# A change to a kernel

A Trainium2 kernel in raw Bass. Each change is traced through the code before it is run; then its result is given, and at the end why.

## The inputs

From the reference program:

~~~python
kernel_name = 'mk_adj_resnorm_d2_adj_r2_de5e19'
_drawn_inputs = setup_inputs
def setup_inputs(seed: int=0):
    np.random.seed(seed)
    _w = jnp.asarray
    def _rec_inputs():
        import jax
        import jax.numpy as jnp
        _gk = jax.random.key(seed)
        x = -9.806e-05 + 1 * jax.random.normal(jax.random.fold_in(_gk, 1), (2048, 64), jnp.float32)
        _a = jax.random.bernoulli(jax.random.fold_in(_gk, 2), 0.000976562, (2048, 2048))
        _af = _a.astype(jnp.float32)
        adj = _af
        return (x, adj)
    x, adj = _rec_inputs()
    def _L0_gnn_setup():
        import jax, jax.numpy as jnp
        import numpy as np
        N, D_IN, D_OUT = (4096, 64, 64)
        MAX_NEIGH = 100
        DECAY = 0.5
        key = jax.random.key(seed)
        k1, k2, k3, k4 = jax.random.split(key, 4)
        stdv = 1.0 / np.sqrt(D_OUT)
        inputs = {'input': jax.random.normal(k1, (N, D_IN), dtype=jnp.float32), 'adj': jax.random.randint(k2, (N, N), 0, 2).astype(jnp.float32), 'weight': jax.random.uniform(k3, (D_IN, D_OUT), minval=-stdv, maxval=stdv, dtype=jnp.float32), 'bias': jax.random.uniform(k4, (D_OUT,), minval=-stdv, maxval=stdv, dtype=jnp.float32)}
        return inputs
    _L0_gnn_all = _L0_gnn_setup()
    _L0_gnn_in = {k: v for k, v in _L0_gnn_all.items() if k in ('weight', 'bias')}
    del _L0_gnn_all
    def _L1_gnn_setup():
        import jax, jax.numpy as jnp
        import numpy as np
        N, D_IN, D_OUT = (8192, 64, 64)
        AVG_DEG = 32.0
        L2_EPS = 1e-12
        key = jax.random.key(seed)
        kx, ka, kw, kb = jax.random.split(key, 4)
        X = jax.random.normal(kx, (N, D_IN), dtype=jnp.float32)
        adj = (jax.random.uniform(ka, (N, N)) < AVG_DEG / N).astype(jnp.float32)
        bound = 1.0 / np.sqrt(2 * D_IN)
        W = jax.random.uniform(kw, (2 * D_IN, D_OUT), dtype=jnp.float32, minval=-bound, maxval=bound)
        b = jax.random.uniform(kb, (D_OUT,), dtype=jnp.float32, minval=-bound, maxval=bound)
        return {'X': X, 'adj': adj, 'W': W, 'b': b}
    _L1_gnn_all = _L1_gnn_setup()
    _L1_gnn_in = {k: v for k, v in _L1_gnn_all.items() if k in ('W', 'b')}
    del _L1_gnn_all
    return {'x': x, 'adj': adj, 'L0_gnn_weight': _L0_gnn_in['weight'], 'L0_gnn_bias': _L0_gnn_in['bias'], 'L1_gnn_W': _L1_gnn_in['W'], 'L1_gnn_b': _L1_gnn_in['b']}
def setup_inputs(seed=0):
    import zlib
    import numpy as np
    out = dict(_drawn_inputs(seed))
    spreads = {}
    factors = {'L1_gnn_b': 3.942}
    for name, (base, spread) in spreads.items():
        noise = np.random.default_rng([zlib.crc32(name.encode()), seed]).standard_normal(out[name].shape)
        drawn = base * np.exp(spread * noise) if base else spread * noise
        out[name] = jnp.asarray(drawn.astype(out[name].dtype))
    for name, factor in factors.items():
        out[name] = (out[name] * factor).astype(out[name].dtype)
    return out
~~~

## The kernel

This version passes the check below. Lines that stand in the diff are not repeated here, as marked.

~~~python
from contextlib import ExitStack
import concourse.bass as bass
from concourse import mybir
P = 128
N, D = 2048, 64
NB = N // P
PARTS = 3
PD = PARTS * D
CH = 512
RT = CH // P
PAIRS = N // (2 * CH)
# ... lines 12 to 23 stand in the diff
F32 = mybir.dt.float32
BF16 = mybir.dt.bfloat16
I16 = mybir.dt.int16
def build(nc, x, adj, w0, b0, w1, b1, out):
    with ExitStack() as ctx:
        def sb(name, shape, dt):
            return ctx.enter_context(nc.sbuf_tensor(name, shape, dt))
        def psum(name, shape, dt):
            return ctx.enter_context(nc.psum_tensor(name, shape, dt))
        def sem(name):
# ... lines 34 to 47 stand in the diff
        rest = sb("rest", [P, P], BF16)
        ident16 = sb("ident16", [P, P], BF16)
        ident32 = sb("ident32", [P, P], F32)
        wd0 = sb("wd0", [P, 2, D], F32)
# ... lines 52 to 95 stand in the diff
        def nth(p, b):
            return p * NB + NB - 1 - b
        x_v = x.rearrange("(t p) d -> p t d", p=P)
        out_v = out.rearrange("(t p) d -> p t d", p=P)
        adj_v = adj.rearrange("(c r p) (q n) -> c q p r n", r=RT, p=P, n=QB * P)
# ... lines 101 to 107 stand in the diff
                        u = p * UNITS + 2 * q + c
                        if u >= RING:
                            v = u - RING
                            old = (v // UNITS, 2 * (NB // QB - 1 - v % UNITS // 2), v % 2)
                            sp.wait_ge(tmp_full, number[("adj", old)] + 1)
                        sp.dma_start(stage[:, u % RING, :, :],
                                     adj_v[2 * p + c, NB // QB - 1 - q]).then_inc(adj_loaded[u % RING], 16)
            for g in range(NB // RT):
                sp.wait_ge(out_ready, g + 1)
                sp.dma_start(out_v[:, g * RT:(g + 1) * RT, :],
                             outs[:, g * RT:(g + 1) * RT, :]).then_inc(stored, 16)
# ... lines 119 to 170 stand in the diff
            def link(ins):
                steps[0] += 1
                ins.then_inc(chain, 1)
                dve.wait_ge(chain, steps[0])
            roots = [0]
            def tmp_bank(f):
# ... lines 177 to 284 stand in the diff
                n = number[f]
                if n >= 2:
                    pe.wait_ge(tmp_read, n - 1)
                return tmp[:, n % 2, :]
            def transpose_adj(i):
                p, bp, c = groups[i]
                u = unit(p, bp, c)
                pe.wait_ge(adj_loaded[u % RING], 16 * (u // RING + 1))
                bank = tmp_bank(("adj", groups[i])).bitcast(BF16)
                halves = stage[:, u % RING, :, :].bitcast(BF16)
                for k in range(2):
                    for r in range(RT):
                        j0 = ((2 * bp + k) % QB) * P
                        last = nc.tensor.transpose(bank[:, k * CH + r * P:k * CH + (r + 1) * P],
                                                   halves[:, r, 2 * j0 + 1:2 * (j0 + P):2], ident16[:, :])
                last.then_inc(tmp_full, 1)
            def count(p, b, c):
                n = nth(p, b)
                i0 = (2 * p + c) * CH
                if n >= 1:
                    pe.wait_ge(w_ready[c], n)
                pe.wait_ge(tmp_read, number[("adj", (p, b // 2, c))] + 1)
                if b < NB - 1:
                    nc.tensor.matmul(cnt[:, c, :], rest[:, :], adjT[:, b + 1, i0:i0 + CH], start=False, stop=False,
                                     skip_group_check=True)
                nc.tensor.matmul(cnt[:, c, :], suffix[:, :], adjT[:, b, i0:i0 + CH], start=(b == NB - 1), stop=True,
                                 skip_group_check=True).then_inc(cnt_done[c], 1)
# ... lines 312 to 395 stand in the diff
    import numpy as _np
    import concourse.bacc as _bacc
    from concourse import mybir as _mybir
    from concourse.bass_utils import run_bass_kernel_spmd as _run
    nc = _bacc.Bacc("TRN2", target_bir_lowering=False, num_devices=1)
    arrays, args = {}, []
    for name in _INS:
        a = _np.ascontiguousarray(inputs[name])
        arrays[f"in_{name}_dram"] = a
        args.append(nc.dram_tensor(f"in_{name}_dram", a.shape, _mybir.dt.from_np(a.dtype), kind="ExternalInput").ap())
    for i, (shape, dtype) in enumerate(_OUTS):
        dt = _mybir.dt.from_np(_np.dtype(dtype))
        args.append(nc.dram_tensor(f"out_{i}_dram", shape, dt, kind="ExternalOutput").ap())
    build(nc, *args)
    r = _run(nc, [arrays], core_ids=[0])
    return r.results[0]["out_0_dram"]
~~~

## The check

Each version is built for the chip and then run in the instruction-level simulator with its race detector on. The run must end, and the outputs must be finite and agree with the reference within bounds. A version can fail by a data race, a semaphore race, a deadlock, NaN or inf, wrong values, a read of memory that it has not written, or a refusal by the build. The simulator fills memory that was never written with NaN and refuses most reads of bytes that still belong to an earlier tile. The race detector takes semaphore waits and drains, with what follows from them, as order. Queue order serves between TensorE's matmuls and transposes, except in the row-tile case below; on another engine it does not order a compute instruction's write after an earlier compute instruction's read, whatever the distance. It also counts as data races, when nothing orders them, two engines on one PSUM bank and 32-partition quadrant, reads included; two matmuls from different row tiles of one tiling mode into one bank and quadrant; and two Pool instructions in which different Q7 cores both read or both write the same 16 partitions, the cores being counted from each operand's start partition. A wait on an engine's compute instruction covers its earlier compute instructions. Most reads of SBUF or PSUM bytes last written under another tensor's name are refused, padding included.

## Change 1, to the kernel above

~~~diff
--- before.py
+++ after.py
@@ -12,12 +12,17 @@
 QB = 4
 UNITS = 2 * NB // QB
 RING = 8
+WRING = 4
+PT = 2 * RT
+SECOND = NB
 TS = 256
 NEIGH = 100
 EXP1 = 128
 LN_EPS = 1e-5
 SS_MIN = 1e-24
 SUP_SCALE = 2.0 ** (127 - NEIGH)
+LAYER1 = [(0, 0), (0, 1), (1, 0), (0, 2), (1, 1), (2, 0), (1, 2), (2, 1), (3, 0), (2, 2), (3, 1), (3, 2)]
+ROOTS = [(g, 1 - step) for g, step in LAYER1 if step < 2]
 ALU = mybir.AluOpType
 ACT = mybir.ActivationFunctionType
 AX_X = mybir.AxisListType.X
@@ -34,14 +39,15 @@
             return ctx.enter_context(nc.semaphore(name))
         stage = sb("stage", [P, RING, RT, QB * P], F32)
         adjT = sb("adjT", [P, NB, N], BF16)
-        wts = sb("wts", [P, 2, 2, CH], BF16)
+        wts = sb("wts", [P, 2, WRING, CH], BF16)
         xs = sb("xs", [P, NB, D], F32)
         xb = sb("xb", [P, NB, D], F32)
         xT = sb("xT", [P, NB // 2, P], F32)
         sup32 = sb("sup32", [P, NB, D], F32)
+        left32 = sb("left32", [P, NB, D], F32)
         sup = sb("sup", [P, NB, PD], BF16)
         x1 = sb("x1", [P, NB, D], F32)
-        x1T = sb("x1T", [P, NB // 2, P], F32)
+        x1T = sb("x1T", [P, PT // 2, P], F32)
         yu = sb("yu", [P, NB, 2, D], F32)
         ysp = sb("ysp", [P, NB, PD + 2], BF16)
         suffix = sb("suffix", [P, P], BF16)
@@ -52,44 +58,56 @@
         wd1 = sb("wd1", [P, 2, 2, D], F32)
         b0row = sb("b0row", [P, D], F32)
         b1row = sb("b1row", [P, D], F32)
-        t0 = sb("t0", [P, RT, D], F32)
-        t1 = sb("t1", [P, RT, D], F32)
-        t2 = sb("t2", [P, RT, D], F32)
-        col = sb("col", [P, 8, RT], F32)
+        t0 = sb("t0", [P, 2 * PT, D], F32)
+        t1 = sb("t1", [P, 2 * PT, D], F32)
+        t2 = sb("t2", [P, 2 * PT, D], F32)
+        var = sb("var", [P, 2, 2 * PT], F32)
+        root = sb("root", [P, 2, 2 * PT], F32)
+        small = sb("small", [P, 4, 2 * PT], F32)
         outs = sb("outs", [P, NB, D], F32)
-        acc = psum("acc", [P, 2 * RT, TS], F32)
+        acc = psum("acc", [P, PT, TS], F32)
         tmp = psum("tmp", [P, 2, CH], F32)
         cnt = psum("cnt", [P, 2, CH], F32)
-        x_loaded = sem("x_loaded")
+        agg = [cnt[:, :, :].rearrange("p b (h n) -> p (b h) n", h=2), acc[:, 0:RT, :], acc[:, RT:PT, :],
+               tmp[:, :, :].rearrange("p b (h n) -> p (b h) n", h=2)]
+        x_loaded = [sem(f"x_loaded{h}") for h in range(2)]
+        w0_loaded = sem("w0_loaded")
         par_loaded = sem("par_loaded")
         adj_loaded = [sem(f"adj_loaded{i}") for i in range(RING)]
+        wd_zeroed = sem("wd_zeroed")
         zeroed = sem("zeroed")
+        ident32_ready = sem("ident32_ready")
         consts = sem("consts")
+        xT_done = sem("xT_done")
+        xT_ready = sem("xT_ready")
+        sup_done = sem("sup_done")
+        sup_steps = sem("sup_steps")
+        sup_left = sem("sup_left")
+        sup_ready = sem("sup_ready")
         tmp_full = sem("tmp_full")
         tmp_read = sem("tmp_read")
         cnt_done = [sem(f"cnt_done{i}") for i in range(2)]
         w_ready = [sem(f"w_ready{i}") for i in range(2)]
         w_used = [sem(f"w_used{i}") for i in range(2)]
-        sup_ready = sem("sup_ready")
         acc_read = sem("acc_read")
         x1_ready = sem("x1_ready")
         y_ready = sem("y_ready")
+        diag_ready = sem("diag_ready")
         agg_done = sem("agg_done")
-        agg_read = sem("agg_read")
         chain = sem("chain")
-        to_act = sem("to_act")
-        from_act = sem("from_act")
+        to_root = sem("to_root")
+        rooted = sem("rooted")
         out_ready = sem("out_ready")
         stored = sem("stored")
-        X_FILLS = 4
-        groups = [(p, 7 - k, c) for p in range(PAIRS) for k in range(NB // 2) for c in range(2)]
-        fills = [("x", h) for h in range(2)] + [("sup", h) for h in range(2)]
-        Y0_AT = 6
+        groups = [(p, NB // 2 - 1 - k, c) for p in range(PAIRS) for k in range(NB // 2) for c in range(2)]
+        fills = []
         for i, g in enumerate(groups):
-            if i == 2 * (NB // 2) + Y0_AT:
-                fills += [("x1T", 0), ("x1T", 1), ("yu", 0), ("yu", 1)]
+            if i == SECOND + 7:
+                fills += [("x1T", 0)]
+            if i == SECOND + 8:
+                fills += [("yu", 0, 0), ("yu", 0, 1)]
             fills.append(("adj", g))
-        fills += [("x1T", 2), ("x1T", 3), ("yu", 2), ("yu", 3)]
+        fills += [("x1T", 1), ("yu", 1, 0), ("yu", 1, 1)]
         number = {f: i for i, f in enumerate(fills)}
         def unit(p, bp, c):
             return p * UNITS + (NB // QB - 1 - bp // 2) * 2 + c
@@ -101,7 +119,8 @@
         block = ctx.enter_context(nc.Block())
         @block.sync
         def _(sp):
-            sp.dma_start(xs[:, :, :], x_v).then_inc(x_loaded, 16)
+            for h in (1, 0):
+                sp.dma_start(xs[:, h * PT:(h + 1) * PT, :], x_v[:, h * PT:(h + 1) * PT, :]).then_inc(x_loaded[h], 16)
             for p in range(PAIRS):
                 for q in range(NB // QB):
                     for c in range(2):
@@ -119,52 +138,76 @@
             sp.wait_ge(stored, 16 * (NB // RT))
         @block.gpsimd
         def _(pool):
+            nc.gpsimd.memset(ident32[:], 0.0).then_inc(zeroed, 1)
+            nc.gpsimd.memset(ident16[:], 0.0).then_inc(zeroed, 1)
             nc.gpsimd.memset(suffix[:], -float(EXP1)).then_inc(zeroed, 1)
             nc.gpsimd.memset(rest[:], -float(EXP1)).then_inc(zeroed, 1)
-            nc.gpsimd.memset(ident16[:], 0.0).then_inc(zeroed, 1)
-            nc.gpsimd.memset(ident32[:], 0.0).then_inc(zeroed, 1)
-            nc.gpsimd.memset(wd0[:], 0.0).then_inc(zeroed, 1)
-            nc.gpsimd.memset(wd1[:], 0.0).then_inc(zeroed, 1)
-            nc.gpsimd.memset(ysp[:, :, PD:PD + 2], 1.0).then_inc(zeroed, 1)
-            pool.wait_ge(zeroed, 7)
             def select(t, op, fill, s=1):
                 return nc.gpsimd.affine_select(out=t[:, :], in_=t[:, :], compare_op=op, fill=fill, base=0,
                                                pattern=[[-s, P]], channel_multiplier=s)
-            select(ident32, ALU.not_equal, 1.0).then_inc(consts, 1)
+            pool.wait_ge(zeroed, 4)
+            select(ident32, ALU.not_equal, 1.0).then_inc(ident32_ready, 1)
             select(ident16, ALU.not_equal, 1.0).then_inc(consts, 1)
             select(suffix, ALU.is_ge, 0.0).then_inc(consts, 1)
             select(rest, ALU.is_ge, 0.0, -1).then_inc(consts, 1)
-            pool.wait_ge(consts, 4)
+            pool.wait_ge(consts, 3)
             select(suffix, ALU.not_equal, float(EXP1 * NEIGH)).then_inc(consts, 1)
             select(rest, ALU.not_equal, -float(EXP1 * (NEIGH + 1))).then_inc(consts, 1)
+            nc.gpsimd.memset(ysp[:, :, PD:PD + 2], 1.0).then_inc(consts, 1)
+            for k, h in enumerate((1, 0)):
+                v = slice(h * PT, (h + 1) * PT)
+                pool.wait_ge(sup_steps, 3 * k + 2)
+                nc.gpsimd.tensor_tensor(left32[:, v, :], sup32[:, v, :], sup[:, v, 0:D],
+                                        ALU.subtract).then_inc(sup_left, 1)
+                pool.wait_ge(sup_steps, 3 * k + 3)
+                nc.gpsimd.tensor_tensor(sup[:, v, 2 * D:3 * D], left32[:, v, :], sup[:, v, D:2 * D],
+                                        ALU.subtract).then_inc(sup_ready, 1)
+            for p in range(PAIRS):
+                for c in range(2):
+                    pool.wait_ge(cnt_done[c], (p + 1) * NB)
+                for b in range(p * PT, (p + 1) * PT):
+                    d = adjT[:, b, b * P:(b + 1) * P]
+                    nc.gpsimd.tensor_tensor(d, d, ident16[:, :], ALU.add).then_inc(diag_ready, 1)
         @block.scalar
         def _(act):
-            act.wait_ge(zeroed, 7)
+            act.wait_ge(wd_zeroed, 2)
             for h in range(2):
-                act.dma_start(wd0[h * D:(h + 1) * D, h, :], w0).then_inc(par_loaded, 16)
+                act.dma_start(wd0[h * D:(h + 1) * D, h, :], w0).then_inc(w0_loaded, 16)
+            act.dma_start(b0row[:, :], b0.partition_broadcast(P)).then_inc(par_loaded, 16)
+            act.dma_start(b1row[:, :], b1.partition_broadcast(P)).then_inc(par_loaded, 16)
+            for h in range(2):
                 act.dma_start(wd1[h * D:(h + 1) * D, h, 0, :], w1[D:2 * D, :]).then_inc(par_loaded, 16)
                 act.dma_start(wd1[h * D:(h + 1) * D, h, 1, :], w1[0:D, :]).then_inc(par_loaded, 16)
-            act.dma_start(b0row[:, :], b0.partition_broadcast(P)).then_inc(par_loaded, 16)
-            act.dma_start(b1row[:, :], b1.partition_broadcast(P)).then_inc(par_loaded, 16)
-            def root(n):
-                act.wait_ge(to_act, n + 1)
-                nc.scalar.activation(col[:, 1, :], col[:, 0, :], ACT.Sqrt).then_inc(from_act, 1)
+            for k, h in enumerate((1, 0)):
+                act.wait_ge(xT_done, k + 1)
+                nc.scalar.copy(xT[:, 4 * h:4 * h + 4, :],
+                               acc[:, 2 * h:2 * h + 2, :].rearrange("p a (b n) -> p (a b) n", n=P)).then_inc(xT_ready, 1)
+            for k, h in enumerate((1, 0)):
+                v = slice(h * PT, (h + 1) * PT)
+                act.wait_ge(sup_done, k + 1)
+                nc.scalar.activation(sup32[:, v, :], acc[:, 4 + 2 * h:6 + 2 * h, :].rearrange("p a (b d) -> p (a b) d", d=D),
+                                     ACT.Copy, scale=SUP_SCALE).then_inc(sup_steps, 1)
+                act.wait_ge(sup_steps, 3 * k + 1)
+                nc.scalar.copy(sup[:, v, 0:D], sup32[:, v, :]).then_inc(sup_steps, 1)
+                act.wait_ge(sup_left, k + 1)
+                nc.scalar.copy(sup[:, v, D:2 * D], left32[:, v, :]).then_inc(sup_steps, 1)
+            def take_root(n, k, v):
+                act.wait_ge(to_root, n + 1)
+                nc.scalar.activation(root[:, k, v], var[:, k, v], ACT.Sqrt).then_inc(rooted, 1)
             for p in range(PAIRS):
                 for b in reversed(range(NB)):
                     for c in range(2):
                         n = nth(p, b)
                         act.wait_ge(cnt_done[c], n + 1)
-                        if n >= 2:
-                            act.wait_ge(w_used[c], n - 1)
-                        nc.scalar.activation(wts[:, c, b % 2, :].bitcast(I16), cnt[:, c, :],
+                        if n >= WRING:
+                            act.wait_ge(w_used[c], n - WRING + 1)
+                        nc.scalar.activation(wts[:, c, b % WRING, :].bitcast(I16), cnt[:, c, :],
                                              ACT.Relu).then_inc(w_ready[c], 1)
-                    if p == 1 and b in (15, 14):
-                        root(15 - b)
-            root(2)
-            root(3)
-            for g in range(NB // RT):
-                root(4 + 2 * g)
-                root(5 + 2 * g)
+                    if p == 1 and b == 12:
+                        take_root(0, 0, slice(0, PT))
+            take_root(1, 0, slice(0, PT))
+            for n, (g, k) in enumerate(ROOTS):
+                take_root(2 + n, k, slice(RT * g, RT * g + RT))
         @block.vector
         def _(dve):
             steps = [0]
@@ -177,108 +220,107 @@
                 n = number[f]
                 dve.wait_ge(tmp_full, n + 1)
                 return tmp[:, n % 2, :]
-            def split(src, dst, work):
-                link(nc.vector.tensor_copy(dst[:, :, 0:D], src))
-                link(nc.vector.tensor_tensor(work, src, dst[:, :, 0:D], ALU.subtract))
-                link(nc.vector.tensor_copy(dst[:, :, D:2 * D], work))
-                return nc.vector.tensor_tensor(dst[:, :, 2 * D:3 * D], work, dst[:, :, D:2 * D], ALU.subtract)
             def spread(v):
-                return v.unsqueeze(2).to_broadcast([P, RT, D])
-            def newton_root():
-                to = roots[0]
+                return v.unsqueeze(2).to_broadcast([P, v.shape[1], D])
+            def inverse_root(k, v):
                 roots[0] += 1
-                dve.wait_ge(from_act, to + 1)
-                link(nc.vector.reciprocal(col[:, 2, :], col[:, 1, :]))
-                link(nc.vector.tensor_tensor(col[:, 2, :], col[:, 2, :], col[:, 0, :], ALU.mult))
-                link(nc.vector.tensor_tensor(col[:, 2, :], col[:, 2, :], col[:, 1, :], ALU.add))
-                link(nc.vector.tensor_scalar(col[:, 2, :], col[:, 2, :], 0.5, None, ALU.mult))
-                link(nc.vector.reciprocal(col[:, 3, :], col[:, 2, :]))
-            def layernorm(src, dst):
-                link(nc.vector.reduce_sum(col[:, 4, :], src[:, :, :], AX_X))
-                link(nc.vector.scalar_tensor_tensor(out=t2[:, :, :], in0=spread(col[:, 4, :]), scalar=-1.0 / D,
-                                                    in1=src[:, :, :], op0=ALU.mult, op1=ALU.add))
-                link(nc.vector.tensor_tensor(t1[:, :, :], t2[:, :, :], t2[:, :, :], ALU.mult))
-                link(nc.vector.reduce_sum(col[:, 5, :], t1[:, :, :], AX_X))
-                nc.vector.tensor_scalar(col[:, 0, :], col[:, 5, :], 1.0 / D, LN_EPS,
-                                        ALU.mult, ALU.add).then_inc(to_act, 1)
-                newton_root()
-                return nc.vector.tensor_tensor(dst, t2[:, :, :], spread(col[:, 3, :]), ALU.mult)
-            def finish_layer0(ch):
-                c, t = ch % 2, ch * RT
-                sums = acc[:, c * RT:(c + 1) * RT, 0:PD].rearrange("p t (k d) -> p t d k", k=PARTS)
-                dve.wait_ge(w_used[c], (ch // 2 + 1) * NB)
-                nc.vector.reduce_sum(t0[:, :, :], sums, AX_X).then_inc(acc_read, 1)
-                dve.wait_ge(acc_read, ch + 1)
-                link(nc.vector.tensor_tensor(t0[:, :, :], t0[:, :, :], xb[:, t:t + RT, :], ALU.add))
-                layernorm(t0, x1[:, t:t + RT, :]).then_inc(x1_ready, 1)
-            def x1_transposed(ch):
-                bank = tmp_bank(("x1T", ch))
-                nc.vector.tensor_copy(x1T[:, 2 * ch:2 * ch + 2, :],
-                                      bank[:, 0:2 * P].rearrange("p (k n) -> p k n", k=2)).then_inc(tmp_read, 1)
-            def layer1_products(ch):
-                bank = tmp_bank(("yu", ch))
-                t = ch * RT
-                yv = yu[:, t:t + RT, :, :]
-                nc.vector.tensor_copy(yv, bank.rearrange("p (t s d) -> p t s d", t=RT, s=2)).then_inc(tmp_read, 1)
-                dve.wait_ge(tmp_read, number[("yu", ch)] + 1)
-                split(yu[:, t:t + RT, 0, :], ysp[:, t:t + RT, :], t0[:, :, :]).then_inc(y_ready, 1)
-                link(nc.vector.tensor_tensor(yu[:, t:t + RT, 1, :], yu[:, t:t + RT, 1, :],
-                                             b1row[:, :].unsqueeze(1).to_broadcast([P, RT, D]), ALU.add))
-            for h in range(2):
-                bank = tmp_bank(("x", h))
-                nc.vector.tensor_copy(xT[:, 4 * h:4 * h + 4, :],
-                                      bank.rearrange("p (k n) -> p k n", k=4)).then_inc(tmp_read, 1)
-            for h in range(2):
-                bank = tmp_bank(("sup", h))
-                nc.vector.tensor_scalar(sup32[:, 8 * h:8 * h + 8, :], bank.rearrange("p (t d) -> p t d", d=D),
-                                        SUP_SCALE, None, ALU.mult).then_inc(tmp_read, 1)
-            dve.wait_ge(tmp_read, X_FILLS)
-            split(sup32[:, :, :], sup[:, :, :], xb[:, :, :]).then_inc(sup_ready, 1)
-            dve.wait_ge(sup_ready, 1)
-            dve.wait_ge(par_loaded, 16 * 8)
-            dve.wait_ge(x_loaded, 16)
-            link(nc.vector.tensor_tensor(xb[:, :, :], xs[:, :, :],
-                                         b0row[:, :].unsqueeze(1).to_broadcast([P, NB, D]), ALU.add))
+                dve.wait_ge(rooted, roots[0])
+                y, h = small[:, 2, v], small[:, 3, v]
+                link(nc.vector.reciprocal(y, root[:, k, v]))
+                link(nc.vector.tensor_tensor(h, y, y, ALU.mult))
+                link(nc.vector.scalar_tensor_tensor(out=h, in0=h, scalar=-0.5, in1=var[:, k, v],
+                                                    op0=ALU.mult, op1=ALU.mult))
+                link(nc.vector.scalar_tensor_tensor(out=h, in0=h, scalar=1.5, in1=y, op0=ALU.add, op1=ALU.mult))
+                return spread(h)
+            def center(v):
+                link(nc.vector.reduce_sum(small[:, 0, v], t0[:, v, :], AX_X))
+                link(nc.vector.scalar_tensor_tensor(out=t2[:, v, :], in0=spread(small[:, 0, v]), scalar=-1.0 / D,
+                                                    in1=t0[:, v, :], op0=ALU.mult, op1=ALU.add))
+            def variance(k, v):
+                link(nc.vector.tensor_tensor(t1[:, v, :], t2[:, v, :], t2[:, v, :], ALU.mult))
+                link(nc.vector.reduce_sum(small[:, 1, v], t1[:, v, :], AX_X))
+                nc.vector.tensor_scalar(var[:, k, v], small[:, 1, v], 1.0 / D, LN_EPS,
+                                        ALU.mult, ALU.add).then_inc(to_root, 1)
+            def finish_layer0(p, step):
+                v, w = slice(0, PT), slice(p * PT, (p + 1) * PT)
+                if step == 0:
+                    for c in range(2):
+                        dve.wait_ge(w_used[c], (p + 1) * NB)
+                        sums = acc[:, c * RT:(c + 1) * RT, 0:PD].rearrange("p t (k d) -> p t d k", k=PARTS)
+                        nc.vector.reduce_sum(t0[:, c * RT:(c + 1) * RT, :], sums, AX_X).then_inc(acc_read, 1)
+                if step == 1:
+                    dve.wait_ge(acc_read, 2 * p + 2)
+                    link(nc.vector.tensor_tensor(t0[:, v, :], t0[:, v, :], xb[:, w, :], ALU.add))
+                    center(v)
+                if step == 2:
+                    variance(0, v)
+                if step == 4:
+                    r = inverse_root(0, v)
+                    nc.vector.tensor_tensor(x1[:, w, :], t2[:, v, :], r, ALU.mult).then_inc(x1_ready, 1)
+                if step == 6:
+                    bank = tmp_bank(("x1T", p))
+                    nc.vector.tensor_copy(x1T[:, :, :], bank.rearrange("p (k n) -> p k n", k=4)).then_inc(tmp_read, 1)
+                if step == 7:
+                    for h in range(2):
+                        bank = tmp_bank(("yu", p, h))
+                        t = p * PT + h * RT
+                        nc.vector.tensor_copy(yu[:, t:t + RT, :, :],
+                                              bank.rearrange("p (t s d) -> p t s d", t=RT, s=2)).then_inc(tmp_read, 1)
+                    dve.wait_ge(tmp_read, number[("yu", p, 1)] + 1)
+                if step == 8:
+                    link(nc.vector.tensor_copy(ysp[:, w, 0:D], yu[:, w, 0, :]))
+                    link(nc.vector.tensor_tensor(t0[:, v, :], yu[:, w, 0, :], ysp[:, w, 0:D], ALU.subtract))
+                    link(nc.vector.tensor_copy(ysp[:, w, D:2 * D], t0[:, v, :]))
+                    nc.vector.tensor_tensor(ysp[:, w, 2 * D:3 * D], t0[:, v, :], ysp[:, w, D:2 * D],
+                                            ALU.subtract).then_inc(y_ready, 1)
+                if step == 9:
+                    link(nc.vector.tensor_tensor(yu[:, w, 1, :], yu[:, w, 1, :],
+                                                 b1row[:, :].unsqueeze(1).to_broadcast([P, PT, D]), ALU.add))
+            nc.vector.memset(wd0[:], 0.0).then_inc(wd_zeroed, 1)
+            nc.vector.memset(wd1[:], 0.0).then_inc(wd_zeroed, 1)
             for i, g in enumerate(groups):
                 p, bp, c = g
-                if i == 2 * (NB // 2) + 2:
-                    finish_layer0(0)
-                    finish_layer0(1)
-                if i == 2 * (NB // 2) + Y0_AT:
-                    x1_transposed(0)
-                    x1_transposed(1)
-                    layer1_products(0)
-                    layer1_products(1)
+                if i == 4:
+                    dve.wait_ge(par_loaded, 16 * 6)
+                    dve.wait_ge(x_loaded[0], 16)
+                    dve.wait_ge(x_loaded[1], 16)
+                    link(nc.vector.tensor_tensor(xb[:, :, :], xs[:, :, :],
+                                                 b0row[:, :].unsqueeze(1).to_broadcast([P, NB, D]), ALU.add))
+                if i > SECOND + 1:
+                    finish_layer0(0, i - SECOND - 2 if i < SECOND + 7 else i - SECOND - 1)
                 bank = tmp_bank(("adj", g))
                 i0 = (2 * p + c) * CH
                 nc.vector.tensor_copy(adjT[:, 2 * bp:2 * bp + 2, i0:i0 + CH],
                                       bank.bitcast(BF16).rearrange("p (k n) -> p k n", k=2)).then_inc(tmp_read, 1)
-            finish_layer0(2)
-            finish_layer0(3)
-            x1_transposed(2)
-            x1_transposed(3)
-            layer1_products(2)
-            layer1_products(3)
-            for g in range(NB // RT):
-                t = g * RT
-                bank = acc[:, (g % 2) * RT:(g % 2 + 1) * RT, :]
-                dve.wait_ge(agg_done, g + 1)
-                nc.vector.tensor_scalar(col[:, 6, :], bank[:, :, PD], 1.0, 1.0, ALU.add, ALU.max).then_inc(agg_read, 1)
-                nc.vector.reduce_sum(t0[:, :, :], bank[:, :, 0:PD].rearrange("p t (k d) -> p t d k", k=PARTS),
-                                     AX_X).then_inc(agg_read, 1)
-                dve.wait_ge(agg_read, 2 * (g + 1))
-                link(nc.vector.reciprocal(col[:, 7, :], col[:, 6, :]))
-                link(nc.vector.tensor_tensor(t0[:, :, :], t0[:, :, :], yu[:, t:t + RT, 0, :], ALU.add))
-                link(nc.vector.tensor_tensor(t0[:, :, :], t0[:, :, :], spread(col[:, 7, :]), ALU.mult))
-                link(nc.vector.tensor_tensor(t0[:, :, :], t0[:, :, :], yu[:, t:t + RT, 1, :], ALU.add))
-                link(nc.vector.tensor_scalar(t0[:, :, :], t0[:, :, :], 0.0, None, ALU.max))
-                link(nc.vector.tensor_tensor(t1[:, :, :], t0[:, :, :], t0[:, :, :], ALU.mult))
-                link(nc.vector.reduce_sum(col[:, 5, :], t1[:, :, :], AX_X))
-                nc.vector.tensor_scalar(col[:, 0, :], col[:, 5, :], SS_MIN, None, ALU.max).then_inc(to_act, 1)
-                newton_root()
-                link(nc.vector.tensor_tensor(t0[:, :, :], t0[:, :, :], spread(col[:, 3, :]), ALU.mult))
-                link(nc.vector.tensor_tensor(t0[:, :, :], t0[:, :, :], x1[:, t:t + RT, :], ALU.add))
-                layernorm(t0, outs[:, t:t + RT, :]).then_inc(out_ready, 1)
+            for step in range(10):
+                finish_layer0(1, step)
+            def layer1(g, step):
+                v, w = slice(RT * g, RT * g + RT), slice(RT * g, RT * g + RT)
+                a, b, c = t0[:, v, :], t1[:, v, :], t2[:, v, :]
+                if step == 0:
+                    dve.wait_ge(agg_done, g + 1)
+                    nc.vector.tensor_scalar(small[:, 2, v], agg[g][:, :, PD], 1.0, None, ALU.max).then_inc(chain, 1)
+                    nc.vector.reduce_sum(a, agg[g][:, :, 0:PD].rearrange("p t (k d) -> p t d k", k=PARTS),
+                                         AX_X).then_inc(chain, 1)
+                    steps[0] += 2
+                    dve.wait_ge(chain, steps[0])
+                    link(nc.vector.reciprocal(small[:, 3, v], small[:, 2, v]))
+                    link(nc.vector.tensor_tensor(a, a, spread(small[:, 3, v]), ALU.mult))
+                    link(nc.vector.tensor_tensor(a, a, yu[:, w, 1, :], ALU.add))
+                    link(nc.vector.scalar_tensor_tensor(out=b, in0=a, scalar=0.0, in1=a, op0=ALU.max, op1=ALU.mult))
+                    link(nc.vector.reduce_sum(small[:, 0, v], b, AX_X))
+                    nc.vector.tensor_scalar(var[:, 1, v], small[:, 0, v], SS_MIN, None, ALU.max).then_inc(to_root, 1)
+                if step == 1:
+                    r = inverse_root(1, v)
+                    link(nc.vector.scalar_tensor_tensor(out=a, in0=a, scalar=0.0, in1=r, op0=ALU.max, op1=ALU.mult))
+                    link(nc.vector.tensor_tensor(a, a, x1[:, w, :], ALU.add))
+                    center(v)
+                    variance(0, v)
+                if step == 2:
+                    r = inverse_root(0, v)
+                    nc.vector.tensor_tensor(outs[:, w, :], c, r, ALU.mult).then_inc(out_ready, 1)
+            for g, step in LAYER1:
+                layer1(g, step)
         @block.tensor
         def _(pe):
             def tmp_bank(f):
@@ -312,84 +354,89 @@
             def weigh(p, b, c):
                 n = nth(p, b)
                 pe.wait_ge(w_ready[c], n + 1)
-                if n == 0:
-                    pe.wait_ge(sup_ready, 1)
+                if p == 0 and b in (NB - 1, PT - 1):
+                    pe.wait_ge(sup_ready, 1 if b >= PT else 2)
                 if b == NB - 1 and p > 0:
                     pe.wait_ge(acc_read, 2 * (p - 1) + c + 1)
                 for r in range(RT):
-                    last = nc.tensor.matmul(acc[:, c * RT + r, 0:PD], wts[:, c, b % 2, r * P:(r + 1) * P],
+                    last = nc.tensor.matmul(acc[:, c * RT + r, 0:PD], wts[:, c, b % WRING, r * P:(r + 1) * P],
                                             sup[:, b, :], start=(b == NB - 1 and r % 2 == 0), stop=(b == 0),
                                             skip_group_check=True)
                 last.then_inc(w_used[c], 1)
-            def transpose_x1(ch):
-                pe.wait_ge(x1_ready, ch + 1)
-                bank = tmp_bank(("x1T", ch))
-                for k in range(2):
+            def transpose_x1(p):
+                pe.wait_ge(x1_ready, p + 1)
+                bank = tmp_bank(("x1T", p))
+                for k in range(4):
+                    t = p * PT + 2 * k
                     last = nc.tensor.transpose(bank[:, k * P:(k + 1) * P],
-                                               x1[:, ch * RT + 2 * k:ch * RT + 2 * k + 2, :].rearrange("p t d -> p (t d)"),
-                                               ident32[:, :])
+                                               x1[:, t:t + 2, :].rearrange("p t d -> p (t d)"), ident32[:, :])
                 last.then_inc(tmp_full, 1)
-            def multiply_x1(ch):
-                pe.wait_ge(tmp_read, number[("x1T", ch)] + 1)
-                bank = tmp_bank(("yu", ch))
-                for k in range(2):
-                    last = nc.tensor.matmul(bank[:, k * TS:(k + 1) * TS], x1T[:, 2 * ch + k, :],
-                                            wd1[:, :, :, :].rearrange("p t s d -> p (t s d)"), start=True, stop=True)
-                last.then_inc(tmp_full, 1)
+            def multiply_x1(p):
+                pe.wait_ge(par_loaded, 16 * 6)
+                pe.wait_ge(tmp_read, number[("x1T", p)] + 1)
+                for h in range(2):
+                    bank = tmp_bank(("yu", p, h))
+                    for k in range(2):
+                        last = nc.tensor.matmul(bank[:, k * TS:(k + 1) * TS], x1T[:, 2 * h + k, :],
+                                                wd1[:, :, :, :].rearrange("p t s d -> p (t s d)"),
+                                                start=True, stop=True)
+                    last.then_inc(tmp_full, 1)
+            def aggregate(g, half):
+                for r in range(RT):
+                    t = g * RT + r
+                    for b in range(half * PT, half * PT + PT):
+                        last = nc.tensor.matmul(agg[g][:, r, 0:PD + 1], adjT[:, b, t * P:(t + 1) * P],
+                                                ysp[:, b, 0:PD + 1], start=(b == 0 and r % 2 == 0),
+                                                stop=(b == NB - 1), skip_group_check=True)
+                if half == 1:
+                    last.then_inc(agg_done, 1)
+            pe.wait_ge(ident32_ready, 1)
+            for n, h in enumerate((1, 0)):
+                pe.wait_ge(x_loaded[h], 16)
+                for k in range(4):
+                    t = h * PT + 2 * k
+                    last = nc.tensor.transpose(acc[:, 2 * h + k // 2, (k % 2) * P:(k % 2 + 1) * P],
+                                               xs[:, t:t + 2, :].rearrange("p t d -> p (t d)"), ident32[:, :])
+                last.then_inc(xT_done, 1)
+            pe.wait_ge(w0_loaded, 32)
+            for n, h in enumerate((1, 0)):
+                pe.wait_ge(xT_ready, n + 1)
+                for k in range(4):
+                    last = nc.tensor.matmul(acc[:, 4 + 2 * h + k // 2, (k % 2) * P:(k % 2 + 1) * P],
+                                            xT[:, 4 * h + k, :], wd0[:, :, :].rearrange("p t d -> p (t d)"),
+                                            start=True, stop=True)
+                last.then_inc(sup_done, 1)
             pe.wait_ge(consts, 6)
-            pe.wait_ge(x_loaded, 16)
-            for h in range(2):
-                bank = tmp[:, h, :]
-                for k in range(4):
-                    t = 8 * h + 2 * k
-                    last = nc.tensor.transpose(bank[:, k * P:(k + 1) * P],
-                                               xs[:, t:t + 2, :].rearrange("p t d -> p (t d)"), ident32[:, :])
-                last.then_inc(tmp_full, 1)
-            pe.wait_ge(par_loaded, 16 * 8)
-            for h in range(2):
-                bank = tmp_bank(("sup", h))
-                for k in range(4):
-                    last = nc.tensor.matmul(bank[:, k * P:(k + 1) * P], xT[:, 4 * h + k, :],
-                                            wd0[:, :, :].rearrange("p t d -> p (t d)"), start=True, stop=True)
-                last.then_inc(tmp_full, 1)
             transpose_adj(0)
             transpose_adj(1)
-            i = 2
-            before = None
-            for p in range(PAIRS):
-                for b in reversed(range(NB)):
-                    count(p, b, 0)
-                    if before:
-                        weigh(*before, 0)
-                    if i < len(groups):
-                        if i == 2 * (NB // 2) + Y0_AT:
+            blocks = [(p, b) for p in range(PAIRS) for b in reversed(range(NB))]
+            for n, (p, b) in enumerate(blocks):
+                for c in range(2):
+                    count(p, b, c)
+                    if n > 0:
+                        weigh(*blocks[n - 1], c)
+                    if c == 0 and n + 2 < len(groups):
+                        if n + 2 == SECOND + 7:
                             transpose_x1(0)
-                            transpose_x1(1)
+                        if n + 2 == SECOND + 8:
                             multiply_x1(0)
-                            multiply_x1(1)
-                        transpose_adj(i)
-                        i += 1
-                    count(p, b, 1)
-                    if before:
-                        weigh(*before, 1)
-                    before = (p, b)
-            weigh(*before, 0)
-            weigh(*before, 1)
-            for ch in (2, 3):
-                transpose_x1(ch)
-            for ch in (2, 3):
-                multiply_x1(ch)
-            pe.wait_ge(y_ready, 4)
+                        transpose_adj(n + 2)
+            weigh(*blocks[-1], 0)
+            weigh(*blocks[-1], 1)
+            pe.wait_ge(y_ready, 1)
+            pe.wait_ge(diag_ready, PT)
+            aggregate(0, 0)
+            pe.wait_ge(acc_read, 2 * PAIRS)
+            aggregate(1, 0)
+            aggregate(2, 0)
+            transpose_x1(1)
+            multiply_x1(1)
+            pe.wait_ge(tmp_read, len(fills))
+            aggregate(3, 0)
+            pe.wait_ge(y_ready, 2)
+            pe.wait_ge(diag_ready, NB)
             for g in range(NB // RT):
-                if g >= 2:
-                    pe.wait_ge(agg_read, 2 * (g - 1))
-                for r in range(RT):
-                    for b in range(NB):
-                        t = g * RT + r
-                        last = nc.tensor.matmul(acc[:, (g % 2) * RT + r, 0:PD + 1], adjT[:, b, t * P:(t + 1) * P],
-                                                ysp[:, b, 0:PD + 1], start=(b == 0 and r % 2 == 0),
-                                                stop=(b == NB - 1), skip_group_check=True)
-                last.then_inc(agg_done, 1)
+                aggregate(g, 1)
 _INS = ['x', 'adj', 'L0_gnn_weight', 'L0_gnn_bias', 'L1_gnn_W', 'L1_gnn_b']
 _OUTS = [((N, D), 'float32')]
 def kernel(**inputs):
~~~

### Trace

1. Hunks in order.
 - Constants: WRING=4, PT=8, SECOND=16, LAYER1, ROOTS.
 - Buffers: `wts` gets 4 slots, `left32` is new, `x1T` is halved, t0..t2 grow to 16 rows, `col` becomes `var`/`root`/`small`. `agg` aliases cnt, both acc halves and tmp.
 - Semaphores: many are split; `agg_read` and `to_act` go. `fills` loses x and sup.
 - SP: x arrives in halves.
 - Pool: constants, residual subtractions, diagonal add to adjT.
 - ACT: parameter DMAs, xT and sup copies, roots.
 - DVE: stepped layer 0, new inverse root, interleaved layer 1.
 - PE: x and sup through acc, transposes at n+2, aggregation in halves.

2. Space. The larger buffers per partition: stage 65536, adjT 65536, wts 8192; xs, xb, xT, sup32 and left32 20480; sup 6144, x1 4096, x1T 2048, yu 8192, ysp 6208; t0..t2 12288; outs 4096. That is 202816. The masks, identities, weights, bias rows and small columns add 3840, giving 206656 against about 208 KiB. PSUM: acc 4 banks, tmp 2, cnt 2, in all 8. Both fit.

3. Setup. Pool's four memsets reach zeroed=4. `consts` gets ident16, suffix and rest (3), then two selects and the ysp memset (6), which matches PE's `wait_ge(consts, 6)`. DVE zeroes wd0 and wd1, and ACT waits wd_zeroed 2 before its DMAs. w0_loaded totals 32; par_loaded totals 2+4=6 DMAs, 96, which is what both waiters ask. Every DMA wait is for the full total of its semaphore.

4. x through acc. Each bank holds two acc rows. x for h=1 uses rows 2,3 (bank 1), h=0 rows 0,1 (bank 0); sup h=1 uses rows 6,7 (bank 3), h=0 rows 4,5 (bank 2). ACT reads bank 1 while PE writes bank 0, then bank 0 while PE writes bank 3, then bank 3 while PE writes bank 2. No bank is shared, and `xT_done`, `xT_ready` and `sup_done` order each handover. The four start=True products per bank accumulate nothing, so clearing bits is harmless.

5. Does weigh(0,15,1) overwrite bank 2 before ACT has read sup for h=0? `sup_ready` 1 only covers h=1. But weigh first does `pe.wait_ge(w_ready[c], n + 1)`, and that ReLU follows both sup passes in the ACT stream; a wait on it covers earlier ACT instructions. Closed.

6. The split. ACT makes sup_steps 1, 2, 3 for h=1 and 4, 5, 6 for h=0. Pool waits 3k+2 before subtracting and 3k+3 before the last part; ACT waits sup_left k+1 before copying left32. PE waits sup_ready 1 at b=15 (tiles 8..15) and 2 at b=7. Every reader has its writer. Pool touches SBUF only, as the Trainium skill's PSUM page requires.

7. wts ring. For n=16 (p=1, b=15) the slot is 3; the previous user is n=12 (b=3), and `wait_ge(w_used[c], n - WRING + 1)` asks 13, so weigh of n=12 is done. Count n waits w_ready n, protecting cnt.

8. tmp numbering. adj 0..22 are 0..22, x1T0 is 23, adj23 is 24, yu0 25 and 26, adj24 27, adj31 34, x1T1 35, yu1 36 and 37; len is 38. PE issues x1T0 at n=21 before adj23 and yu0 at n=22 before adj24. DVE reads in the same order: i=23 gives step 6, i=24 step 7, i=25 step 8; step 5 does nothing. SP's old unit, for u=8, is (0,6,0), number 2, wait 3: the last group of that stage slot.

9. Is there a cycle around layer 0's first half? DVE at i=18 waits w_used 16. PE does weigh of block 15 at n=16, needing adj groups 16 and 17 only, read already. weigh(1,15,c) then waits acc_read c+1, supplied by i=18. DVE's i=20 gives to_root 1. ACT takes the root after block 19, whose counts need groups 18 and 19. DVE waits rooted 1 at i=22. PE at n=20 needs groups 20 and 21, copied before that wait. x1T0 waits tmp_read 22 and x1_ready, both reachable. yu(0,1) waits 25, given by adj23's copy. No cycle.

10. Diagonal. Pool waits both cnt_done at 16(p+1), so all counts of those columns have read adjT. For p=0 it writes b 0..7, columns 0..1023; p=1 counts read columns from 1024. aggregate(0,0) waits diag_ready 8, and half 1 waits 16. Half 0 of groups 2 and 3 touches no diagonal block. The added 1 supplies both the self term and the count's +1, so dropping `+ yu[..., 0, :]` and the added 1.0 is right. Layer 0 never reads the altered bytes: its weights come from earlier counts.

11. Aggregation banks. agg[0] is cnt: the last weighs waited w_ready 32 for both c, so ACT has read it. acc waits acc_read 4. tmp waits tmp_read 38. Within a bank, r even with b=0 clears the bits and r odd's first product overwrites. Half 1 keeps start False, so it accumulates. Width 193 fits in 256. DVE reads agg[g] after agg_done g+1 while PE writes another group's banks; no group is reused, so the loss of agg_read costs nothing.

12. Tail waits. aggregate(0,0) needs y_ready 1, from i=25. acc_read 4 needs w_used 32, already issued. x1T1 needs x1_ready 2, which needs rooted 2, taken after ACT's loop. y_ready 2 follows yu1. All reachable.

13. Do roots and calls match? Layer 0 uses roots 1 and 2. In LAYER1 the requests are g0k1=3, g0k0=4, g1k1=5, g1k0=6, up to g3k0=10. The inverse_root calls wait 3 at (0,1), 4 at (0,2), 5 at (1,1), 6 at (1,2), 7 at (2,1), 8 at (2,2), 9 at (3,1), 10 at (3,2). Each meets its own root, and ROOTS has the same order.

14. DVE hazards. Could p=1's reduce into t0 overtake step 8's unlinked last subtract? Step 9's `link` at i=26 covers it. x1's multiply reads t2 unlinked; later links precede center of p=1. var[:, k, v] is rewritten only after its rooted wait. In layer 1 each group has its own rows; the first two ops write different buffers, and `steps[0] += 2` waits for both.

15. Numerics. h = y²·(-0.5)·var, then (h+1.5)·y: a Newton step for 1/sqrt. At var=1e-24, y is 1e12 and y² 1e24, finite. (max(a,0))·a is the squared ReLU. Scaling by 2^27 in the ACT Copy is exact in fp32. out_ready rises in group order, as SP's stores expect.

16. No fault found. The riskiest new access is weigh's first write into acc bank 2 after sup was computed there; `pe.wait_ge(w_ready[c], n + 1)` closes it. What remains is builder legality of the rearranged aliases and broadcasts, which look regular. The forecast is a pass.

Verdict before the run: it passes the check (chance of passing: 88 in 100).

### Result

The version passed the check.

## Why change 1 passed

A near version failed with a semaphore race:

~~~text
SemaphoreRace: PE (I-717) waits for semaphore $100 x_loaded >= 16, which can be met by SP (I-52) (incremented it to 16) and also by SP (I-53) (incremented it to 32): on hardware the wait may pass after either.
~~~

From that version to this one:

~~~diff
--- before.py
+++ after.py
@@ -71,5 +71,5 @@
         agg = [cnt[:, :, :].rearrange("p b (h n) -> p (b h) n", h=2), acc[:, 0:RT, :], acc[:, RT:PT, :],
                tmp[:, :, :].rearrange("p b (h n) -> p (b h) n", h=2)]
-        x_loaded = sem("x_loaded")
+        x_loaded = [sem(f"x_loaded{h}") for h in range(2)]
         w0_loaded = sem("w0_loaded")
         par_loaded = sem("par_loaded")
@@ -121,5 +121,5 @@
         def _(sp):
             for h in (1, 0):
-                sp.dma_start(xs[:, h * PT:(h + 1) * PT, :], x_v[:, h * PT:(h + 1) * PT, :]).then_inc(x_loaded, 16)
+                sp.dma_start(xs[:, h * PT:(h + 1) * PT, :], x_v[:, h * PT:(h + 1) * PT, :]).then_inc(x_loaded[h], 16)
             for p in range(PAIRS):
                 for q in range(NB // QB):
@@ -168,6 +168,5 @@
                 for b in range(p * PT, (p + 1) * PT):
                     d = adjT[:, b, b * P:(b + 1) * P]
-                    last = nc.gpsimd.tensor_tensor(d, d, ident16[:, :], ALU.add)
-                    last.then_inc(diag_ready, 1)
+                    nc.gpsimd.tensor_tensor(d, d, ident16[:, :], ALU.add).then_inc(diag_ready, 1)
         @block.scalar
         def _(act):
@@ -284,5 +283,6 @@
                 if i == 4:
                     dve.wait_ge(par_loaded, 16 * 6)
-                    dve.wait_ge(x_loaded, 32)
+                    dve.wait_ge(x_loaded[0], 16)
+                    dve.wait_ge(x_loaded[1], 16)
                     link(nc.vector.tensor_tensor(xb[:, :, :], xs[:, :, :],
                                                  b0row[:, :].unsqueeze(1).to_broadcast([P, NB, D]), ALU.add))
@@ -393,5 +393,5 @@
             pe.wait_ge(ident32_ready, 1)
             for n, h in enumerate((1, 0)):
-                pe.wait_ge(x_loaded, 16 * (n + 1))
+                pe.wait_ge(x_loaded[h], 16)
                 for k in range(4):
                     t = h * PT + 2 * k
@@ -425,5 +425,5 @@
             weigh(*blocks[-1], 1)
             pe.wait_ge(y_ready, 1)
-            pe.wait_ge(diag_ready, 1)
+            pe.wait_ge(diag_ready, PT)
             aggregate(0, 0)
             pe.wait_ge(acc_read, 2 * PAIRS)
@@ -435,5 +435,5 @@
             aggregate(3, 0)
             pe.wait_ge(y_ready, 2)
-            pe.wait_ge(diag_ready, 2)
+            pe.wait_ge(diag_ready, NB)
             for g in range(NB // RT):
                 aggregate(g, 1)
~~~

The easiest place to break is the x load, now two DMAs in flight together: `for h in (1, 0)` issues both with nothing between them. The passing version gives each half its own semaphore, `x_loaded[h]`. Each receives exactly one increment of 16, so PE's `pe.wait_ge(x_loaded[h], 16)` can be met only when that half has landed. DVE waits for both halves before it reads all of `xs`.

The near version put both DMAs on one `x_loaded`, and PE waited for 16 before transposing the h=1 half. The message names that wait (I-717) and the two SP increments (I-52, I-53), either of which could meet it. The deciding rule comes from the message and from the Trainium skill's DMA page: completion is not FIFO, each of up to 16 engines posts its own +1, and two in-flight DMAs sharing a semaphore can fill an intermediate count together. On a chip, PE could therefore transpose `xs` bytes that had not landed; not run there. The near version's DVE wait for 32 was a full total and sound. The diff also raises PE's two `diag_ready` waits from 1 and 2 to `PT` and `NB`, since Pool increments once for each of eight blocks per pass; the message does not report those waits.

The kernel before the change was protected by loading x in a single DMA. `adj_loaded` does receive two DMAs per semaphore, but SP issues the second only after `tmp_full`, which follows PE's wait for the first.

The trace in hindsight. The forecast was right. Step 3 came nearest to deciding it, but it asserted the DMA waits generally and never quoted the `x_loaded[h]` wait or asked what two halves in flight would do to one counter.

Step 3 is false in "Every DMA wait is for the full total of its semaphore": each `adj_loaded` entry totals 32 over two trips, and PE first waits for 16. SP's `tmp_full` wait orders that case. The counts of 206656 bytes, 38 fills and roots 3 to 10 recompute.

The pass settles, for the simulator, step 16's doubt about rearranged aliases and broadcasts, which had been left as a guess.

To carry over. When one DMA load is split into several issued back to back, check that every wait for less than the final total has its own semaphore, or that the later DMA is issued only after that wait has passed or after the increments that it counts have arrived.
